# Re-ordered start-up of a hand-synchronised attention, scan and experts kernel: kernel-power chain, weight splits, first-batch normalised input, and the early slots of the static plan

A Trainium2 kernel in raw Bass, reviewed for correctness before it was run.

## The reference

~~~python
import numpy as np
import jax
import jax.numpy as jnp
def _softmax(x, axis=-1):
    return jax.nn.softmax(x, axis=axis)
def _gelu(x):
    return jax.nn.gelu(x, approximate=True)
def _silu(x):
    return jax.nn.silu(x)
def _sigmoid(x):
    return jax.nn.sigmoid(x)
def _layernorm(x, axis=-1, eps=1e-05):
    m = jnp.mean(x, axis=axis, keepdims=True)
    v = jnp.var(x, axis=axis, keepdims=True)
    return (x - m) / jnp.sqrt(v + eps)
def _scatter_add(tgt, idx, src, axis=0):
    return tgt.at[idx].add(src)
def _segment_sum(src, seg, n):
    return jax.ops.segment_sum(src, seg, n)
kernel_name = 'mk_prb_d1_jaxref_r4_78d7f6'
def setup_inputs(seed: int=0):
    np.random.seed(seed)
    _w = jnp.asarray
    def _L0_attn_setup():
        import jax, jax.numpy as jnp
        import numpy as np
        D_MODEL = 256
        D_STATE = 16
        D_CONV = 4
        EXPAND = 2
        D_INNER = D_MODEL * EXPAND
        B_SZ = 2
        SEQ = 1024
        key = jax.random.key(seed)
        ks = jax.random.split(key, 11)
        rn = lambda i, shape, scale=1.0: jax.random.normal(ks[i], shape, jnp.float32) * scale
        return {'x': rn(0, (B_SZ, SEQ, D_MODEL)), 'W_in': rn(1, (D_MODEL, D_INNER), D_MODEL ** (-0.5)), 'b_in': rn(2, (D_INNER,), 0.01), 'conv_w': rn(3, (D_INNER, 1, D_CONV), 0.1), 'conv_b': rn(4, (D_INNER,), 0.01), 'A': rn(5, (D_STATE, D_STATE), 0.1), 'Bp': rn(6, (D_STATE,)), 'Cp': rn(7, (D_STATE,)), 'Dp': rn(8, (1,)), 'W_out': rn(9, (D_INNER, D_MODEL), D_INNER ** (-0.5)), 'b_out': rn(10, (D_MODEL,), 0.01)}
    _L0_attn_in = _L0_attn_setup()
    def _L0_ffn_setup():
        import jax, jax.numpy as jnp
        import numpy as np
        NUM_HEADS = 16
        TOP_K = 2
        key = jax.random.key(seed)
        ks = jax.random.split(key, 5)
        B, S, D, E = (4, 512, 256, 8)
        scale = 0.02
        return {'x': jax.random.normal(ks[0], (B, S, D), dtype=jnp.float32), 'W_qkv': jax.random.normal(ks[1], (D, 3 * D), dtype=jnp.float32) * scale, 'b_qkv': jnp.zeros((3 * D,), dtype=jnp.float32), 'W_gate': jax.random.normal(ks[2], (D, E), dtype=jnp.float32) * scale, 'b_gate': jnp.zeros((E,), dtype=jnp.float32), 'W_experts': jax.random.normal(ks[3], (E, D, D), dtype=jnp.float32) * scale, 'b_experts': jnp.zeros((E, D), dtype=jnp.float32)}
    _L0_ffn_in = _L0_ffn_setup()
    _d = {'L0_attn_x': _L0_attn_in['x'], 'L0_attn_W_in': _L0_attn_in['W_in'], 'L0_attn_b_in': _L0_attn_in['b_in'], 'L0_attn_conv_w': _L0_attn_in['conv_w'], 'L0_attn_conv_b': _L0_attn_in['conv_b'], 'L0_attn_A': _L0_attn_in['A'], 'L0_attn_Bp': _L0_attn_in['Bp'], 'L0_attn_Cp': _L0_attn_in['Cp'], 'L0_attn_Dp': _L0_attn_in['Dp'], 'L0_attn_W_out': _L0_attn_in['W_out'], 'L0_attn_b_out': _L0_attn_in['b_out'], 'L0_ffn_W_qkv': _L0_ffn_in['W_qkv'], 'L0_ffn_b_qkv': _L0_ffn_in['b_qkv'], 'L0_ffn_W_gate': _L0_ffn_in['W_gate'], 'L0_ffn_b_gate': _L0_ffn_in['b_gate'], 'L0_ffn_W_experts': _L0_ffn_in['W_experts'], 'L0_ffn_b_experts': _L0_ffn_in['b_experts']}
    _x0 = _d['L0_attn_x']
    _d['L0_attn_x'] = jax.random.normal(jax.random.fold_in(jax.random.key(seed), 1), (8, 512, 256), dtype=_x0.dtype)
    del _x0
    return _d
def reference(L0_attn_x, L0_attn_W_in, L0_attn_b_in, L0_attn_conv_w, L0_attn_conv_b, L0_attn_A, L0_attn_Bp, L0_attn_Cp, L0_attn_Dp, L0_attn_W_out, L0_attn_b_out, L0_ffn_W_qkv, L0_ffn_b_qkv, L0_ffn_W_gate, L0_ffn_b_gate, L0_ffn_W_experts, L0_ffn_b_experts):
    def _L0_attn_ref(x, W_in, b_in, conv_w, conv_b, A, Bp, Cp, Dp, W_out, b_out):
        import jax, jax.numpy as jnp
        import numpy as np
        D_MODEL = 256
        D_STATE = 16
        D_CONV = 4
        EXPAND = 2
        D_INNER = D_MODEL * EXPAND
        B_SZ = 2
        SEQ = 1024
        Bsz, S, _ = x.shape
        d_inner = W_in.shape[1]
        u = x @ W_in + b_in
        u = u.transpose(0, 2, 1)
        u = jax.lax.conv_general_dilated(u, conv_w, window_strides=(1,), padding=[(D_CONV - 1, 0)], dimension_numbers=('NCH', 'OIH', 'NCH'), feature_group_count=d_inner) + conv_b[None, :, None]
        u = u.transpose(0, 2, 1)
        At = jnp.tanh(A)
        def step(h, u_t):
            h = jnp.einsum('ij,bdj->bdi', At, h) + u_t[..., None] * Bp
            y = jnp.einsum('j,bdj->bd', Cp, h) + Dp[0] * u_t
            return (h, y)
        h0 = jnp.zeros((Bsz, d_inner, Bp.shape[0]), x.dtype)
        _, ys = jax.lax.scan(step, h0, u.transpose(1, 0, 2))
        y = jax.nn.silu(ys.transpose(1, 0, 2))
        return y @ W_out + b_out
    def _L0_ffn_ref(x, W_qkv, b_qkv, W_gate, b_gate, W_experts, b_experts):
        import jax, jax.numpy as jnp
        import numpy as np
        NUM_HEADS = 16
        TOP_K = 2
        B, S, D = x.shape
        H = NUM_HEADS
        hd = D // H
        E = W_gate.shape[-1]
        qkv = (x @ W_qkv + b_qkv).reshape(B, S, 3, H, hd)
        q, k, v = (qkv[:, :, 0], qkv[:, :, 1], qkv[:, :, 2])
        attn = jnp.einsum('bqhd,bkhd->bhqk', q, k) / jnp.sqrt(jnp.asarray(hd, x.dtype))
        attn = jax.nn.softmax(attn, axis=-1)
        attn_out = jnp.einsum('bhqk,bkhd->bqhd', attn, v).reshape(B, S, D)
        gate = jax.nn.softmax(x @ W_gate + b_gate, axis=-1)
        top_g, top_i = jax.lax.top_k(gate, TOP_K)
        combine = jnp.sum(jax.nn.one_hot(top_i, E, dtype=x.dtype) * top_g[..., None], axis=2)
        expert_out = jnp.einsum('bsd,edf->bsef', x, W_experts) + b_experts
        moe_out = jnp.einsum('bsef,bse->bsf', expert_out, combine)
        return attn_out + moe_out
    x = L0_attn_x
    xn = _layernorm(x, axis=-1)
    x = x + _L0_attn_ref(xn, L0_attn_W_in, L0_attn_b_in, L0_attn_conv_w, L0_attn_conv_b, L0_attn_A, L0_attn_Bp, L0_attn_Cp, L0_attn_Dp, L0_attn_W_out, L0_attn_b_out) + _L0_ffn_ref(xn, L0_ffn_W_qkv, L0_ffn_b_qkv, L0_ffn_W_gate, L0_ffn_b_gate, L0_ffn_W_experts, L0_ffn_b_experts)
    return x
_drawn_inputs = setup_inputs
def setup_inputs(seed=0):
    import zlib
    import numpy as np
    out = dict(_drawn_inputs(seed))
    spreads = {'L0_ffn_b_qkv': (0.0, 0.1),
     'L0_ffn_b_gate': (0.0, 0.273),
     'L0_ffn_b_experts': (0.0, 0.361)}
    factors = {'L0_attn_b_in': 8.0, 'L0_attn_b_out': 6.082, 'L0_ffn_W_qkv': 4.433}
    for name, (base, spread) in spreads.items():
        noise = np.random.default_rng([zlib.crc32(name.encode()), seed]).standard_normal(out[name].shape)
        drawn = base * np.exp(spread * noise) if base else spread * noise
        out[name] = jnp.asarray(drawn.astype(out[name].dtype))
    for name, factor in factors.items():
        out[name] = (out[name] * factor).astype(out[name].dtype)
    return out
~~~

## The kernel before

This version passed the check below.

Parts that the change does not touch are left out, as marked.

~~~python
from collections import namedtuple
from contextlib import ExitStack
import concourse.bass as bass
from concourse import mybir
F32 = mybir.dt.float32
F32R = mybir.dt.float32r
ALU = mybir.AluOpType
ACT = mybir.ActivationFunctionType
AX = mybir.AxisListType
NB = 8
NG = 4 * NB
STEPS = 8 * NG
LAG = 11
END = STEPS + LAG + 5
FREE = STEPS - LAG + 1
NP = 5
NM = 4
W_QK, W_VG, W_E0, W_E1, W_IN, W_OUT, W_E2, W_E3, W_Q0 = range(9)
W_E = (W_E0, W_E1, W_E2, W_E3)
Unit = namedtuple("Unit", "kind b i t read bank use frees item before")
COST = {"T": 0.45, "V": 0.75, "Q": 1.42, "Z": 2.05, "Y": 1.42, "C": 0.45, "M": 1.42, "O": 1.5, "B": 0.25, "D": 1.42,
        "X": 0.15, "P": 0.45}
VECTOR = {"T": {1: 0.7}, "V": {1: 0.2}, "Q": {1: 0.8}, "Z": {1: 1.4}, "P": {1: 0.7}, "X": {1: 0.3},
          "Y": {2: 1.1, 3: 1.1, 4: 1.1, 5: 1.1, 6: 0.85}}
WANTED = {("T", i): -30 for i in range(2)}
WANTED.update({("V", i): -30 for i in range(4)})
WANTED.update({("Z", i): -20 for i in range(2)})
WANTED.update({("Q", i): -30 for i in range(4)})
WANTED.update({("Y", i): 4 * i - 8 for i in range(4)})
WANTED.update({("M", i): 2 * i for i in range(16)})
WANTED.update({("O", i): i // 2 * 8 + 6 + i % 2 * 2 for i in range(4)})
WANTED.update({("C", 0): -12, ("B", 0): -10, ("B", 1): -10, ("B", 2): -10, ("B", 3): -10})
FIRST = {-1: [("T", 0), ("T", 1), ("D", 0), ("D", 1), ("D", 2), ("D", 3)], 0: [("V", 0), ("V", 1), ("V", 2), ("V", 3)],
         1: [("Q", 0), ("Q", 1)]}
def values_at(t):
    m, rest = divmod(t - LAG - 4, 4)
    return (2 * m, 2 * m + 1) if rest == 0 and 0 <= m < STEPS // 4 else ()
def plan():
    steps = {t: [] for t in range(-2, END + 1)}
    at, xh, ln = {}, {0: -1}, {0: -1, 1: 5}
    for t, row in FIRST.items():
        steps[t] = [(k, 0, i) for k, i in row]
        at.update({u: t for u in steps[t]})
    todo = [(k, b, i) for b in range(NB) for k, i in WANTED if b == 0 or k != "B"]
    steps[STEPS + LAG - 1] = [("M", NB - 1, 15)]
    at["M", NB - 1, 15] = STEPS + LAG - 1
    todo = sorted((u for u in todo if u not in at), key=lambda u: 32 * u[1] + WANTED[u[0], u[2]])
    vector = [1.25 * (0 <= t < STEPS) for t in range(END + 40)]
    def load(kind, b, i, t):
        for k, us in VECTOR.get(kind, {}).items():
            vector[t + k] += us
        if (kind, i) == ("V", 3):
            for k in (3, 4, 5, 6):
                vector[t + k] += 0.6
    def after(key, k):
        return at[key] + k if key in at else END
    def soonest(kind, b, i):
        if kind == "T":
            return max([ln.get(b, END) + 5, 9] + [after(("M", b - 2, n), 1) for n in range(16) if b >= 2])
        if kind == "V":
            return max(after(("T", b, 1), 2), 32 * b - 18 if b > 1 else 0)
        if kind == "Q":
            return max(after(("T", b, 1), 1), 32 * b - 10 if i < 2 else 32 * b + 6 if b else 7)
        if kind == "B":
            return 5
        if kind == "Z":
            return max(xh[b] + 5, 4) if b in xh else END
        if kind == "Y":
            t = after(("Z", b, 1), 1) if i == 0 else after(("Y", b, i - 1), 4)
            return max(t, after(("B", 0, 3), 1)) if b == 0 else t
        if kind in "CM":
            return after(("V", b, 3), 8 if kind == "M" else 9)
        return max(after(("Y", b, i // 2 * 2 + 1), 9), after(("C", b, 0), 1))
    def fixed(t):
        pairs = (0 <= t < STEPS) + (LAG <= t < STEPS + LAG)
        return 0.43 * pairs + 0.8 * len(values_at(t))
    last, spent = STEPS + LAG - 4, 0.0
    for t in range(END):
        row = steps[t]
        left = sum(COST[u[0]] for u in todo) + sum(fixed(n) + (COST["X"] + COST["P"]) / 8 for n in range(t, last))
        share = left / max(last - t, 1)
        spent = min(spent, 1.0) + share + 0.7 * max(vector[t] - share, 0.0) - fixed(t) - sum(COST[u[0]] for u in row)
        for u in row:
            load(*u, t)
        g, rest = divmod(t - 8, 8)
        if rest == 0 and 0 <= g < NG:
            row.append(("X", g // 4, g))
            load(*row[-1], t)
            spent -= COST["X"]
        g, rest = divmod(t - LAG - 10, 8)
        if rest == 0 and 0 <= g < NG:
            row.append(("P", g // 4, g))
            load(*row[-1], t)
            spent -= COST["P"]
        bare = fixed(t) < 1.5 and not any(COST[u[0]] > 0.5 for u in row)
        while not values_at(t) and t != STEPS + LAG - 2:
            k = next((k for k, u in enumerate(todo) if soonest(*u) <= t and not (u[0] == "Z" and values_at(t + 1))), None)
            if k is None or spent < COST[todo[k][0]] / 2 - 1.2 * bare or len(row) > 2 and todo[k][0] != "B":
                break
            bare = False
            u = todo.pop(k)
            row.append(u)
            at[u] = t
            spent -= COST[u[0]]
            if u[0] == "Z":
                u = "Z", u[1], 1
                todo.remove(u)
                steps[t + 1].append(u)
                at[u] = t + 1
                break
            load(*u, t)
            if u[0] == "Y" and u[2] == 3:
                xh[u[1] + 1] = max(ln[u[1] + 1] + 5, t + 1)
                ln[u[1] + 2] = max(32 * u[1] + 64 - 29, xh[u[1] + 1] + 1)
                for k, us in ((0, 1.2), (1, 1.2), (3, 0.85), (4, 0.85)):
                    vector[ln[u[1] + 2] + k] += us
    assert not todo, todo
    for b in range(NB):
        assert max(at["Q", b, 0], at["Q", b, 1]) < 32 * b - 5 + 7 * (b == 0)
        assert max(at["Q", b, 2], at["Q", b, 3]) < 32 * b + 11
        assert b == 0 or at["C", b - 1, 0] < at["V", b, 3] + 6
        assert b < 2 or at["M", b - 2, 15] < at["V", b, 3] + 6
        assert b == 0 or xh[b - 1] + 4 < ln[b] + 5 and at["T", b - 1, 1] < ln[b] + 3
    units, n, item, uses, frees, held = {}, 0, 0, [0] * 3, [0] * 3, [None] * 3
    used, free = [-9] * 3, [-9] * 3
    for t, row in steps.items():
        units[t] = []
        for k, (kind, b, i) in enumerate(row):
# ... lines 129 to 131 left out
            uses[bank] += 1
            frees[bank] += kind not in "MO"
            u = Unit(kind, b, i, t, t + (k == len(row) - 1), bank, uses[bank], frees[bank], item, held[bank])
            if kind == "Z":
                assert i == 1 or u.read == t + 1
                free[bank] = END if i == 0 else t
                if i == 1:
                    free[units[t - 1][-1].bank] = t
            item += 2 * (kind in "MO")
            held[bank] = u
            units[t].append(u)
    return units, xh, ln
AT, XH, LN = plan()
UNIT = {(u.kind, u.b, u.i): u for units in AT.values() for u in units}
KRYLOV = {("T", 1): (2, 3), ("D", 0): (4,), ("D", 1): (5,), ("D", 2): (6,), ("D", 3): (7,)}
GATE = [("m", "DVE", 0), ("s", "POOL", 0), ("e", "ACT", 1), ("z", "DVE", 2), ("r", "DVE", 2), ("g", "POOL", 2),
        ("x0", "DVE", 3), ("q0", "DVE", 3), ("w0", "POOL", 3), ("y0", "DVE", 4), ("k0", "DVE", 4), ("d", "DVE", 4),
        ("x1", "DVE", 4), ("q1", "DVE", 4), ("w1", "POOL", 4), ("y1", "DVE", 5), ("k1", "DVE", 5), ("t", "POOL", 5),
        ("c", "POOL", 5), ("h0", "POOL", 5), ("h1", "POOL", 5), ("l", "DVE", 6)]
ON = {name: on for name, on, _ in GATE}
def gate_at(t, engine):
    for b in range(NB):
        for name, on, late in GATE:
            if on == engine and UNIT["V", b, 3].t + 1 + late == t:
                yield b, name
def early(t):
    return AT[t - 1][-1:] if t - 1 in AT else []
def late(t):
    return AT[t][:-1] if t in AT else []
def store_at(b):
    return max(UNIT["P", b, 4 * b + 3].read + 1, UNIT["M", b, 15].read + 2, UNIT["O", b, 3].read + 2)
def gate_count(b, name):
    mine = [n for n, on, _ in GATE if on == ON[name]]
# ... lines 165 to 167 left out
def program(nc, x, wqk, bqk, wqk0, bqk0, wvg, bv, bg, win, bin_, cw, cwt, cb, A, AT_, Bp, Cp, Dp, wout, bout, wexp, bexp, out):
    ctx = ExitStack()
    with ctx:
        def sb(name, shape, dt=F32):
            return ctx.enter_context(nc.sbuf_tensor(name, shape, dt))
        def sem(name):
            return ctx.enter_context(nc.semaphore(name))
        def F(ap):
            return ap.bitcast(F32)
        PS = [ctx.enter_context(nc.psum_tensor(f"PS{i}", [128, 512], F32)) for i in range(4)]
        OB, FB = PS[0], PS[1:4]
        SB = ctx.enter_context(nc.psum_tensor("SB", [128, 2, 512], F32))
        TB = ctx.enter_context(nc.psum_tensor("TB", [128, 2, 512], F32))
# ... lines 181 to 184 left out
        with ExitStack() as start:
            raw2 = start.enter_context(nc.sbuf_tensor("raw2", [128, 2, 512], F32))
            raw3 = start.enter_context(nc.sbuf_tensor("raw3", [128, 2, 512], F32))
            tiny = start.enter_context(nc.sbuf_tensor("tiny", [128, 4, 512], F32))
            kprow = start.enter_context(nc.sbuf_tensor("kprow", [128, 768], F32))
            halves = start.enter_context(nc.sbuf_tensor("halves", [128, 2, 256], F32R))
            sst = start.enter_context(nc.sbuf_tensor("sst", [128, 512], F32R))
# ... lines 192 to 212 left out
        V = sb("V", [128, 2, 4, 16, 17])
# ... lines 214 to 241 left out
        G = sb("G", [128, 6, 4, 8])
# ... lines 243 to 365 left out
        def _(e):
# ... lines 367 to 373 left out
            def unit(u):
# ... lines 375 to 393 left out
                elif u.kind == "V":
                    if i == 0:
                        e.wait_ge(*freed("T", b, 1))
                        if b == 0:
                            e.wait_ge(s_lo[W_VG], 1)
                    ts = slice(128 * i, 128 * i + 128)
                    ins = three(P[:, 0:264], [((xTh[b % 2][:, f, ts], xTl[b % 2][:, f, ts]), (wvh[:, f, :], wvl[:, f, :]))
                                              for f in range(2)])
                elif u.kind == "Q":
                    half, w = divmod(i, 2)
                    if i == 0:
                        e.wait_ge(*freed("T", b, 1))
                        if b == 0:
                            e.wait_ge(s_lo[W_QK], 1)
                    cs = slice(128 * (2 * w + half), 128 * (2 * w + half) + 128)
                    ins = three(P[:, :], [((wqkh[:, f, cs], wqkl[:, f, cs]), (xTh[b % 2][:, f, :], xTl[b % 2][:, f, :]))
# ... lines 410 to 417 left out
                elif u.kind == "Z":
                    if i == 0:
                        e.wait_ge(s_xl, 4 * b + 4)
                        if b == 0:
                            e.wait_ge(s_Rl, 1)
# ... lines 423 to 428 left out
                elif u.kind == "Y":
                    if i == 0:
                        e.wait_ge(*freed("Z", b, 1))
                        if b == 0:
                            e.wait_ge(s_lo[W_IN], 1)
                    ds = slice(128 * i, 128 * i + 128)
                    ins = three(P[:, :], [((winh[:, f, ds], winl[:, f, ds]), (zh[:, f, :], zl[:, f, :]))
# ... lines 436 to 469 left out
            def krylov(s):
                P = TB[:, s % 2, :]
# ... lines 472 to 513 left out
            def values(m):
# ... lines 515 to 522 left out
                    if g % 4 == 0:
                        e.wait_ge(s_V, 4 * (g // 4) + 4)
                for j in range(4):
                    ins = e.matmul(OB[32 * j:32 * j + 17, :], V[:, g // 4 % 2, a, 4 * (g % 4) + j, :],
                                   Pt[:, (2 * m + j % 2) % NP, j // 2, :], start=(a == 0), stop=(a == 3))
                ins.then_inc(s_PV, 1)
            def idle_turns(n):
                for _ in range(n):
                    e.matmul(OB[:, 0:128], ident[:, :], ident[:, :], start=True, stop=True)
            e.wait_ge(s_id, 2)
            e.wait_ge(s_init, 1)
            idle_turns(16)
            for s in range(2):
                krylov(s)
                idle_turns(2)
            for t in range(-1, END):
                if 0 <= t < STEPS:
                    score(t)
                if LAG <= t < STEPS + LAG:
                    turned(t - LAG)
                for m in values_at(t):
                    values(m)
                for u in AT[t]:
                    unit(u)
                    if t == -1:
                        for s in KRYLOV.get((u.kind, u.i), ()):
                            krylov(s)
                            idle_turns(3 * (u.kind == "T"))
                    if t == 0 and (u.kind, u.i) == ("V", 0):
                        krylov(8)
                    if t == 0 and (u.kind, u.i) == ("V", 1):
                        e.wait_ge(s_kv, 17)
                        e.wait_ge(s_ct, 4)
                        e.matmul(TB[:, 1, :], ct, V0[:, :], start=True, stop=True).then_inc(s_kr, 1)
                if 0 <= t < 8 and not AT[t]:
                    idle_turns(4)
        @block.scalar
        def _(e):
            def split(w):
                stg, src, hi, lo, sc = stages[w]
                e.wait_ge(s_w[w], 16)
                e.activation(hi, stg, ACT.Copy, scale=sc).then_inc(s_hi[w], 1)
            def mt_copy(item, P, scale=None):
                if item >= NM:
                    e.wait_ge(s_mt, item - NM + 1)
                elif item == 0:
                    e.wait_ge(s_lo[W_QK], 1)
                if scale is None:
                    return e.copy(mt[:, item % NM, :], P)
                return e.activation(mt[:, item % NM, :], P, ACT.Copy, scale=scale)
            def unit(u):
                P, b, i = FB[u.bank], u.b, u.i
                if u.kind == "P" or u.kind == "Z" and i == 0:
                    return
                e.wait_ge(s_full[u.bank], u.use)
# ... lines 578 to 581 left out
                elif u.kind == "T":
                    if b == 1 and i == 0:
                        e.wait_ge(s_lo[W_E2], 1)
                        e.wait_ge(s_lo[W_E3], 1)
                    e.copy(xTh[b % 2][:, i, :], P[:, :]).then_inc(s_xTh, 1)
                elif u.kind == "V":
                    if b >= 2 and i == 0:
                        e.wait_ge(s_PV, 16 * (b - 1))
                    e.copy(V[:, b % 2, i, :, 0:16], P[:, 0:256].rearrange("p (h d) -> p h d", h=16)).then_inc(s_V, 1)
# ... lines 591 to 635 left out
                elif u.kind == "B":
                    if i == 0:
                        e.wait_ge(s_lo[W_E0], 1)
                        e.wait_ge(s_lo[W_E1], 1)
                    e.copy(Bt[:, i, :], P[:, :]).then_inc(s_free[u.bank], 1)
            def tanh(b, d):
# ... lines 642 to 648 left out
            def y_hi(b, d):
# ... lines 650 to 654 left out
                e.copy(yh[:, d, :], th[:, :]).then_inc(s_yh, 1)
            def x_hi(b, a):
                e.wait_ge(s_xn, 4 * b + a + 1)
                if b and a == 0:
                    e.wait_ge(*full("Y", b - 1, 3))
                e.copy(xhn[:, a, :], xn[:, a, :]).then_inc(s_xh, 1)
            def krylov(s):
                P = TB[:, s % 2, :]
                m = 1 << s
                e.wait_ge(s_kx, s + 1)
                if s < 8:
                    e.copy(Pm[:, (s + 1) % 2, :], P[0:17, 256:290]).then_inc(s_kv, 1)
                e.copy(V0[:, m:2 * m], P[0:17, 0:m]).then_inc(s_kv, 1)
            def at_start(t):
                if t == 0:
                    split(W_E0)
                elif t == 1:
                    e.wait_ge(s_bw, 2)
                    e.copy(bst, bwr).then_inc(s_wh, 1)
                    split(W_E1)
                elif t == 2:
                    e.wait_ge(s_rr[0], 64)
                    e.wait_ge(s_rr[1], 64)
                    e.copy(Rh[:, :], Rraw).then_inc(s_Rh, 1)
                    e.wait_ge(s_srs, 48)
                    e.copy(sst[0:68, :], sraw).then_inc(s_sh, 1)
                elif t == 3:
                    split(W_IN)
                elif t == 4:
                    split(W_E2)
                elif t == 5:
                    split(W_E3)
                elif t == 8:
                    e.wait_ge(s_br, 48)
                    e.copy(bhi, braw).then_inc(s_bh, 1)
                elif t == 12:
                    split(W_OUT)
            for i in (C_A, C_AT):
                e.dma_start(*small[i]).then_inc(s_c[i], 16)
            e.wait_ge(s_kz, 5)
            for i in (C_BP, C_CR):
                e.dma_start(*small[i]).then_inc(s_c[i], 16)
            e.dma_start(stages[W_Q0][0], kp_rows(wqk0)).then_inc(s_w[W_Q0], 16)
            for i in (C_CC, C_D0, C_CP, C_DP):
                e.dma_start(*small[i]).then_inc(s_c[i], 16)
            e.dma_start(stages[W_VG][0], kp_rows(wvg)).then_inc(s_w[W_VG], 16)
            e.wait_ge(s_c[C_A], 16)
            e.wait_ge(s_c[C_AT], 16)
            for k in range(2):
                e.activation(Pm[0:16, 0, 17 * k:17 * k + 16], am[:, k, :], ACT.Tanh).then_inc(s_pm0, 1)
            for s in range(2):
                krylov(s)
            split(W_Q0)
            for t in range(-1, END + 1):
                for u in early(t):
                    unit(u)
                    for s in KRYLOV.get((u.kind, u.i), ()) if t == 0 else ():
                        krylov(s)
                T = t - LAG
                if 0 <= T < STEPS:
                    e.wait_ge(s_ST, T + 1)
                    if T >= NP:
                        e.wait_ge(s_PV, (T - NP) // 2 + 1)
                    elif T < 3:
                        e.wait_ge(s_lo[(W_Q0, W_VG, W_IN)[T]], 1)
                    e.activation(Pt[:, T % NP, :, :], turned_bank(T)[:, :, :], ACT.Exp, scale=0.25).then_inc(s_ex, 1)
                g, rest = divmod(t - LAG - 8, 8)
                if rest == 0 and 0 <= g < NG:
                    e.wait_ge(s_PV, 4 * g + 4)
                    if g:
                        e.wait_ge(*full("P", (g - 1) // 4, g - 1))
                    else:
                        e.wait_ge(s_kr, 1)
                    e.copy(ot[:, :], OB[:, :]).then_inc(s_ot, 1)
                for u in late(t):
                    unit(u)
                    if t == -1:
                        for s in KRYLOV.get((u.kind, u.i), ()):
                            krylov(s)
                        if (u.kind, u.i) == ("T", 1):
                            split(W_VG)
                            split(W_QK)
                    if t == 0 and (u.kind, u.i) == ("V", 0):
                        krylov(8)
                    if t == 0 and (u.kind, u.i) == ("V", 1):
                        e.wait_ge(s_kr, 1)
                        e.wait_ge(s_id, 3)
                        e.copy(kp[:, 256:768], TB[:, 1, :]).then_inc(s_kp, 1)
                        e.wait_ge(s_kp, 1)
                        e.wait_ge(s_c[C_DP], 16)
                        for p in (slice(0, 32), slice(64, 96)):
                            e.activation(kp[p, 256:257], kp[p, 256:257], ACT.Identity,
                                         bias=dpc[p, :]).then_inc(s_kp, 1)
                        e.wait_ge(s_kp, 3)
                        for k in range(4, 8):
                            shifted_rows(e, k, s_rr[1])
                for b, d in y_read(t - 6):
                    y_hi(b, d)
                for b, d in y_read(t - 4):
                    tanh(b, d)
                for b in range(NB):
                    if 0 <= t - XH[b] < 4:
                        x_hi(b, t - XH[b])
                for b, name in gate_at(t, "ACT"):
                    e.wait_ge(*gate_done(b, "s"))
                    e.activation(G[:, 1, :, :], G[:, 0, :, :], ACT.Exp).then_inc(s_gate["ACT"], 1)
                at_start(t)
        @block.vector
        def _(e):
            def split(w):
                stg, src, hi, lo, sc = stages[w]
                e.wait_ge(s_hi[w], 1)
                if w == W_OUT:
                    for a in range(4):
                        e.scalar_tensor_tensor(out=lo[:, a, :], in0=stg[:, a, :], scalar=sc, in1=F(hi)[:, a, :],
                                               op0=ALU.mult, op1=ALU.subtract).then_inc(s_lo[w], 1)
                else:
                    e.tensor_tensor(lo, stg, F(hi), ALU.subtract).then_inc(s_lo[w], 1)
            def conv(b, d, s):
                y, v, n = ys[:, d % 2, :], uc[:, d % 2, :], 4 * b + d
# ... lines 775 to 791 left out
            def unit(u):
                P, b, i = FB[u.bank], u.b, u.i
                if u.kind == "X":
                    e.wait_ge(s_mh, i + 1)
                    ins = e.tensor_tensor(ml[:, :], P[0:16, 0:128], F(mh[:, :]), ALU.subtract)
                elif u.kind == "P":
                    return normalise(i)
# ... lines 799 to 815 left out
                elif u.kind == "Z" and i == 1:
                    for f in range(2):
                        v = UNIT["Z", b, f]
                        e.wait_ge(s_zh, 2 * b + f + 1)
                        e.tensor_tensor(zl[:, f, :], FB[v.bank][:, :], F(zh[:, f, :]),
                                        ALU.subtract).then_inc(s_free[v.bank], 1)
                    return
                elif u.kind == "D":
# ... lines 824 to 849 left out
            def gate(b, name):
                def bc(v):
                    return v.unsqueeze(2).to_broadcast([128, 4, 8])
                def after(*names):
                    for k in names:
                        e.wait_ge(*gate_done(b, k))
# ... lines 856 to 866 left out
                elif name[0] == "x":
                    after(*(("g",) if name == "x0" else ("d", "q0")))
                    ins = e.tensor_reduce(g4[:, 3, :], G[:, src, :, :], AX.X, ALU.max)
                elif name[0] == "q":
                    after("x" + name[1])
                    ins = e.tensor_tensor(G[:, 3, :, :], G[:, src, :, :], bc(g4[:, 3, :]), ALU.is_ge)
                elif name[0] == "y":
                    after("w" + name[1])
                    ins = e.tensor_reduce(g4[:, 4, :], G[:, 3, :, :], AX.X, ALU.max)
                elif name[0] == "k":
                    after("y" + name[1])
                    ins = e.tensor_tensor(G[:, 4 + int(name[1]), :, :], G[:, 3, :, :], bc(g4[:, 4, :]), ALU.is_equal)
                elif name == "d":
                    after("k0")
                    ins = e.scalar_tensor_tensor(out=G[:, 0, :, :], in0=G[:, 4, :, :], scalar=-2.0, in1=G[:, 2, :, :],
                                                 op0=ALU.mult, op1=ALU.add)
                else:
                    after("h0", "h1")
                    if b == 0:
                        e.wait_ge(s_init, 4)
                    ins = e.tensor_tensor(cst[:, :, 20:28], cpad[:, b % 2, :, :], F(cst[:, :, 0:8]), ALU.subtract)
                ins.then_inc(s_gate["DVE"], 1)
            def layer_norm(b, k):
# ... lines 890 to 899 left out
                    e.wait_ge(s_ag, 4 * b + 4)
                    e.tensor_scalar(ve[:, :], mv[:, :, 1], 1e-5, None, ALU.add).then_inc(s_ve, 1)
                if 5 <= k < 9:
                    a = k - 5
                    if a == 0:
                        e.wait_ge(s_rs, b + 1)
                        if b:
                            e.wait_ge(s_xl, 4 * b)
                            e.wait_ge(*full("T", b - 1, 1))
                    e.tensor_scalar(xn[:, a, :], acc[:, b % 3, a, :], mv[:, a, 0:1], rs[:, a:a + 1], ALU.subtract,
                                    ALU.mult).then_inc(s_xn, 1)
            def at_start(t):
                if t == 2:
                    e.wait_ge(s_Rh, 1)
                    e.tensor_tensor(Rl[:, :], Rraw, F(Rh[:, :]), ALU.subtract).then_inc(s_Rl, 1)
                elif t == 3:
                    split(W_IN)
                    e.wait_ge(s_wh, 1)
                    e.tensor_tensor(bst[64:68, :], bwr[64:68, :], F(bst[64:68, :]), ALU.subtract).then_inc(s_sl, 1)
                    e.wait_ge(s_sh, 1)
                    e.tensor_tensor(sst[32:36, :], sraw[32:36, :], F(sst[32:36, :]), ALU.subtract).then_inc(s_sl, 1)
                elif t == 8:
                    e.wait_ge(s_bh, 1)
                    e.tensor_tensor(blo, braw, F(bhi), ALU.subtract).then_inc(s_bl, 1)
                elif t == 13:
                    split(W_OUT)
            def largest(t):
                g, a, jj = t // 8, t % 8 // 2, t % 2
                e.wait_ge(s_S, t + 1)
                if t % 8 == 0 and g >= 2:
                    e.wait_ge(*full("X", (g - 2) // 4, g - 2))
                e.tensor_reduce(mx[:, g % 2, 0:2, 4 * jj + a], SB[:, :, :], AX.X, ALU.max).then_inc(s_mx, 1)
            e.memset(Pm[:, 0, :], 0.0).then_inc(s_kz, 1)
            e.memset(V0[:, 0:1], 0.0).then_inc(s_kz, 1)
# ... lines 934 to 940 left out
            e.memset(F(be[:, :]), 0.0).then_inc(s_init, 1)
            e.wait_ge(s_init, 2)
            e.memset(F(cst[:, :, 0:28]), 1.0).then_inc(s_init, 1)
            e.memset(mx[:, :, :, :], 0.0).then_inc(s_init, 1)
            for k in range(9):
                layer_norm(0, k)
            split(W_Q0)
            for t in range(-1, END + 1):
                if t == 0:
                    unit(UNIT["D", 0, 3])
                if 0 <= t < STEPS:
                    largest(t)
                for s in (3, 2, 1, 0):
                    for b, d in y_read(t - s - 1):
                        conv(b, d, s)
                for u in early(t):
                    if u.kind != "D":
                        unit(u)
                for u in late(t):
                    unit(u)
                    if t == -1 and (u.kind, u.i) == ("T", 1):
                        split(W_VG)
                for b, d in y_read(t - 5):
                    e.wait_ge(s_th, 4 * b + d + 1)
                    e.scalar_tensor_tensor(out=th[:, :], in0=th[:, :], scalar=1.0, in1=ys[:, d % 2, :], op0=ALU.add,
                                           op1=ALU.mult).then_inc(s_y, 1)
                for b, name in gate_at(t, "DVE"):
                    gate(b, name)
                for b in range(1, NB):
                    if t - LN[b] in (0, 1):
                        layer_norm(b, 2 * (t - LN[b]))
# ... lines 972 to 975 left out
                at_start(t)
            e.wait_ge(*freed("P", NB - 1, NG - 1))
            e.wait_ge(s_mt, max(UNIT["O", NB - 1, 3].item, UNIT["M", NB - 1, 15].item) + 2)
            v = acc[:, (NB - 1) % 3, :, 192:256]
            e.tensor_tensor(v, v, at[:, :].rearrange("p (a c) -> p a c", a=4), ALU.add).then_inc(s_last, 1)
        @block.gpsimd
        def _(e):
# ... lines 983 to 994 left out
            def add_attention(g):
# ... lines 996 to 998 left out
                for a in range(4):
                    acc_settled(b, a)
                e.tensor_tensor(v, v, at[:, :].rearrange("p (a c) -> p a c", a=4), ALU.add).then_inc(s_ad, 1)
                for a in range(4):
                    last[b, a] = s_ad, g + 1
            def gate(b, name):
# ... lines 1005 to 1008 left out
                if name == "s":
                    e.wait_ge(*gate_done(b, "m"))
                    ins = e.tensor_tensor(G[:, 0, :, :], G[:, 0, :, :], bc(g4[:, 0, :]), ALU.subtract)
                elif name == "g":
                    e.wait_ge(*gate_done(b, "r"))
# ... lines 1014 to 1033 left out
                    ins = e.tensor_copy(c2[:, :, int(name[1]), 0:8], cpad[:, b % 2, :, :])
                ins.then_inc(s_gate["POOL"], 1)
            def split(w):
                stg, src, hi, lo, sc = stages[w]
                e.wait_ge(s_hi[w], 1)
                e.tensor_tensor(lo, stg, F(hi), ALU.subtract).then_inc(s_lo[w], 1)
            def unit(u):
                if u.kind in "MO":
                    for k in range(2):
                        grow(u.item + k, u.b, u.i % 4 if u.kind == "M" else 2 * (u.i % 2) + k)
                elif u.kind == "P" and u.i < NG - 1:
                    add_attention(u.i)
            e.memset(mhalf[:, :], -0.5).then_inc(s_hp, 1)
            e.memset(ident[:, :], 0.0).then_inc(s_id, 1)
            e.wait_ge(s_id, 1)
            e.affine_select(out=ident[:, :], in_=ident[:, :], compare_op=ALU.not_equal, fill=1.0, base=0,
                            pattern=[[-1, 128]], channel_multiplier=1).then_inc(s_id, 1)
            e.wait_ge(s_id, 2)
            e.memset(tiny[0:68, :, :], 0.0).then_inc(s_tz, 1)
            e.memset(kp, 0.0).then_inc(s_id, 1)
            e.wait_ge(s_id, 3)
            for h in range(2):
                e.memset(F(kst[64 * h + 32:64 * h + 64, 0, :, :]), -1.0).then_inc(s_pad, 1)
                e.wait_ge(s_pad, h + 1)
            e.wait_ge(s_ve, 1)
# ... lines 1059 to 1067 left out
            for r in (1, 2):
                for h in range(2):
                    e.memset(F(kst[64 * h + 32:64 * h + 64, r, :, :]), -1.0).then_inc(s_pad, 1)
                    e.wait_ge(s_pad, 2 * r + h + 1)
            for k in range(8):
                e.memset(wr[:, k:k + 1], float(8 - k)).then_inc(s_wr, 1)
            e.memset(V[:, :, :, :, 16:17], 1.0).then_inc(s_pc, 1)
            split(W_QK)
            e.wait_ge(s_bt, 144)
            e.tensor_tensor(bwr, bwr, binr, ALU.mult).then_inc(s_bw, 1)
            e.wait_ge(s_bw, 1)
            e.tensor_tensor(bwr, bwr, cbr, ALU.add).then_inc(s_bw, 1)
            for t in range(-1, END + 1):
                for b in range(NB):
                    a = t - XH[b] - 1
                    if 0 <= a < 4:
                        e.wait_ge(s_xh, 4 * b + a + 1)
                        e.tensor_tensor(xln[:, a, :], xn[:, a, :], F(xhn[:, a, :]), ALU.subtract).then_inc(s_xl, 1)
                for u in early(t) + late(t):
                    unit(u)
                for b, name in gate_at(t, "POOL"):
                    gate(b, name)
                for b in range(1, NB):
                    if t == LN[b] + 2:
                        e.wait_ge(s_ve, b + 1)
                        e.wait_ge(s_xn, 4 * b)
                        e.tensor_tensor(rs[:, :], ve[:, :], mhalf[:, :], ALU.pow).then_inc(s_rs, 1)
                if t == 1:
                    split(W_E0)
                elif t == 2:
                    split(W_E1)
                elif t == 4:
                    split(W_E2)
                elif t == 5:
                    split(W_E3)
                for b, d in y_read(t - 6):
                    e.wait_ge(s_yh, 4 * b + d + 1)
                    if b == 0 and d < 2:
                        e.wait_ge(*full("B", 0, 3))
                        e.wait_ge(s_be, 48)
                    e.tensor_tensor(yl[:, d, :], th[:, :], F(yh[:, d, :]), ALU.subtract).then_inc(s_yl, 1)
        @block.sync
        def _(e):
# ... lines 1111 to 1125 left out
            def store(b):
                if b < NB - 1:
                    e.wait_ge(s_ad, 4 * b + 4)
                else:
                    e.wait_ge(s_ad, 4 * b + 3)
                    e.wait_ge(s_last, 1)
                e.wait_ge(s_mt, max(UNIT["O", b, 3].item, UNIT["M", b, 15].item) + 2)
                e.dma_start(out[b].rearrange("(a p) d -> p a d", p=128), acc[:, b % 3, :, :]).then_inc(s_out, 16)
            for a in range(4):
                e.dma_start(acc[:, 0, a, :], x[0, 128 * a:128 * a + 128, :]).then_inc(s_x0[a], 16)
            for i in (C_BQ0, C_BQ, C_BG, C_CW):
                load_const(i)
            load_w(W_QK)
            load_w(W_E0)
            load_w(W_E1)
            e.wait_ge(s_tz, 1)
            for p in (0, 32, 64):
# ... lines 1143 to 1156 left out
            for t in range(0, END + 2):
# ... lines 1158 to 1171 left out
                for b in range(NB):
                    if t == store_at(b):
                        store(b)
                        if b + 3 < NB:
                            e.wait_ge(s_out, 16 * b + 16)
                            load_x(b + 3)
            e.wait_ge(s_out, 16 * NB)
def kernel(**inputs):
    import numpy as _np
# ... lines 1181 to 1216 left out
    for name, a in lay.items():
        a = _np.ascontiguousarray(a)
        arrays[f"in_{name}"] = a
        args.append(nc.dram_tensor(f"in_{name}", a.shape, _mybir.dt.from_np(a.dtype), kind="ExternalInput").ap())
    o = nc.dram_tensor("out_0", (8, 512, 256), _mybir.dt.float32, kind="ExternalOutput").ap()
# ... lines 1222 to 1225 left out
~~~

## The change

The change shortens the prologue before the steady loop. The doubling chain `krylov` is spread one step later, so that the first transposes and the `D` projections start sooner. The high and low halves of the first batch's normalised input are produced during the `D` units and ahead of the Pool loop, and `Rh` is built before the expert weight splits. The plan gets matching earliest times: `Q` 2 at 5, `B` at 6, and the second batch's layer norm at 7.

~~~diff
--- before.py
+++ after.py
@@ -36,9 +36,9 @@
     m, rest = divmod(t - LAG - 4, 4)
     return (2 * m, 2 * m + 1) if rest == 0 and 0 <= m < STEPS // 4 else ()
 def plan():
     steps = {t: [] for t in range(-2, END + 1)}
-    at, xh, ln = {}, {0: -1}, {0: -1, 1: 5}
+    at, xh, ln = {}, {0: -1}, {0: -1, 1: 7}
     for t, row in FIRST.items():
         steps[t] = [(k, 0, i) for k, i in row]
         at.update({u: t for u in steps[t]})
     todo = [(k, b, i) for b in range(NB) for k, i in WANTED if b == 0 or k != "B"]
@@ -59,11 +59,11 @@
             return max([ln.get(b, END) + 5, 9] + [after(("M", b - 2, n), 1) for n in range(16) if b >= 2])
         if kind == "V":
             return max(after(("T", b, 1), 2), 32 * b - 18 if b > 1 else 0)
         if kind == "Q":
-            return max(after(("T", b, 1), 1), 32 * b - 10 if i < 2 else 32 * b + 6 if b else 7)
+            return max(after(("T", b, 1), 1), 32 * b - 10 if i < 2 else 32 * b + 6 if b else 5 if i == 2 else 7)
         if kind == "B":
-            return 5
+            return 6
         if kind == "Z":
             return max(xh[b] + 5, 4) if b in xh else END
         if kind == "Y":
             t = after(("Z", b, 1), 1) if i == 0 else after(("Y", b, i - 1), 4)
@@ -142,9 +142,9 @@
             units[t].append(u)
     return units, xh, ln
 AT, XH, LN = plan()
 UNIT = {(u.kind, u.b, u.i): u for units in AT.values() for u in units}
-KRYLOV = {("T", 1): (2, 3), ("D", 0): (4,), ("D", 1): (5,), ("D", 2): (6,), ("D", 3): (7,)}
+KRYLOV = {("T", 1): (1, 2), ("D", 0): (3,), ("D", 1): (4,), ("D", 2): (5,), ("D", 3): (6,)}
 GATE = [("m", "DVE", 0), ("s", "POOL", 0), ("e", "ACT", 1), ("z", "DVE", 2), ("r", "DVE", 2), ("g", "POOL", 2),
         ("x0", "DVE", 3), ("q0", "DVE", 3), ("w0", "POOL", 3), ("y0", "DVE", 4), ("k0", "DVE", 4), ("d", "DVE", 4),
         ("x1", "DVE", 4), ("q1", "DVE", 4), ("w1", "POOL", 4), ("y1", "DVE", 5), ("k1", "DVE", 5), ("t", "POOL", 5),
         ("c", "POOL", 5), ("h0", "POOL", 5), ("h1", "POOL", 5), ("l", "DVE", 6)]
@@ -531,11 +531,10 @@
                     e.matmul(OB[:, 0:128], ident[:, :], ident[:, :], start=True, stop=True)
             e.wait_ge(s_id, 2)
             e.wait_ge(s_init, 1)
             idle_turns(16)
-            for s in range(2):
-                krylov(s)
-                idle_turns(2)
+            krylov(0)
+            idle_turns(2)
             for t in range(-1, END):
                 if 0 <= t < STEPS:
                     score(t)
                 if LAG <= t < STEPS + LAG:
@@ -547,16 +546,16 @@
                     if t == -1:
                         for s in KRYLOV.get((u.kind, u.i), ()):
                             krylov(s)
                             idle_turns(3 * (u.kind == "T"))
-                    if t == 0 and (u.kind, u.i) == ("V", 0):
-                        krylov(8)
-                    if t == 0 and (u.kind, u.i) == ("V", 1):
+                    if t == 0 and u.kind == "V" and u.i < 2:
+                        krylov(7 + u.i)
+                    if t == 0 and (u.kind, u.i) == ("V", 2):
                         e.wait_ge(s_kv, 17)
                         e.wait_ge(s_ct, 4)
                         e.matmul(TB[:, 1, :], ct, V0[:, :], start=True, stop=True).then_inc(s_kr, 1)
-                if 0 <= t < 8 and not AT[t]:
-                    idle_turns(4)
+                if 0 <= t < 4 and not AT[t]:
+                    idle_turns(6)
         @block.scalar
         def _(e):
             def split(w):
                 stg, src, hi, lo, sc = stages[w]
@@ -665,18 +664,17 @@
                 if s < 8:
                     e.copy(Pm[:, (s + 1) % 2, :], P[0:17, 256:290]).then_inc(s_kv, 1)
                 e.copy(V0[:, m:2 * m], P[0:17, 0:m]).then_inc(s_kv, 1)
             def at_start(t):
-                if t == 0:
-                    split(W_E0)
-                elif t == 1:
+                if t == 1:
                     e.wait_ge(s_bw, 2)
                     e.copy(bst, bwr).then_inc(s_wh, 1)
-                    split(W_E1)
-                elif t == 2:
                     e.wait_ge(s_rr[0], 64)
                     e.wait_ge(s_rr[1], 64)
                     e.copy(Rh[:, :], Rraw).then_inc(s_Rh, 1)
+                    split(W_E0)
+                elif t == 2:
+                    split(W_E1)
                     e.wait_ge(s_srs, 48)
                     e.copy(sst[0:68, :], sraw).then_inc(s_sh, 1)
                 elif t == 3:
                     split(W_IN)
@@ -701,11 +699,10 @@
             e.wait_ge(s_c[C_A], 16)
             e.wait_ge(s_c[C_AT], 16)
             for k in range(2):
                 e.activation(Pm[0:16, 0, 17 * k:17 * k + 16], am[:, k, :], ACT.Tanh).then_inc(s_pm0, 1)
-            for s in range(2):
-                krylov(s)
             split(W_Q0)
+            krylov(0)
             for t in range(-1, END + 1):
                 for u in early(t):
                     unit(u)
                     for s in KRYLOV.get((u.kind, u.i), ()) if t == 0 else ():
@@ -730,14 +727,16 @@
                     unit(u)
                     if t == -1:
                         for s in KRYLOV.get((u.kind, u.i), ()):
                             krylov(s)
-                        if (u.kind, u.i) == ("T", 1):
-                            split(W_VG)
-                            split(W_QK)
-                    if t == 0 and (u.kind, u.i) == ("V", 0):
-                        krylov(8)
-                    if t == 0 and (u.kind, u.i) == ("V", 1):
+                            if u.kind == "T":
+                                split((W_VG, W_QK)[s - 1])
+                        if u.kind == "D" and u.i % 2 == 0:
+                            x_hi(0, u.i)
+                            x_hi(0, u.i + 1)
+                    if t == 0 and u.kind == "V" and u.i < 2:
+                        krylov(7 + u.i)
+                    if t == 0 and (u.kind, u.i) == ("V", 2):
                         e.wait_ge(s_kr, 1)
                         e.wait_ge(s_id, 3)
                         e.copy(kp[:, 256:768], TB[:, 1, :]).then_inc(s_kp, 1)
                         e.wait_ge(s_kp, 1)
@@ -751,9 +750,9 @@
                 for b, d in y_read(t - 6):
                     y_hi(b, d)
                 for b, d in y_read(t - 4):
                     tanh(b, d)
-                for b in range(NB):
+                for b in range(1, NB):
                     if 0 <= t - XH[b] < 4:
                         x_hi(b, t - XH[b])
                 for b, name in gate_at(t, "ACT"):
                     e.wait_ge(*gate_done(b, "s"))
@@ -908,13 +907,12 @@
                             e.wait_ge(*full("T", b - 1, 1))
                     e.tensor_scalar(xn[:, a, :], acc[:, b % 3, a, :], mv[:, a, 0:1], rs[:, a:a + 1], ALU.subtract,
                                     ALU.mult).then_inc(s_xn, 1)
             def at_start(t):
-                if t == 2:
+                if t == 3:
                     e.wait_ge(s_Rh, 1)
                     e.tensor_tensor(Rl[:, :], Rraw, F(Rh[:, :]), ALU.subtract).then_inc(s_Rl, 1)
-                elif t == 3:
-                    split(W_IN)
+                elif t == 4:
                     e.wait_ge(s_wh, 1)
                     e.tensor_tensor(bst[64:68, :], bwr[64:68, :], F(bst[64:68, :]), ALU.subtract).then_inc(s_sl, 1)
                     e.wait_ge(s_sh, 1)
                     e.tensor_tensor(sst[32:36, :], sraw[32:36, :], F(sst[32:36, :]), ALU.subtract).then_inc(s_sl, 1)
@@ -949,8 +947,10 @@
                 if t == 0:
                     unit(UNIT["D", 0, 3])
                 if 0 <= t < STEPS:
                     largest(t)
+                if t == 5:
+                    split(W_IN)
                 for s in (3, 2, 1, 0):
                     for b, d in y_read(t - s - 1):
                         conv(b, d, s)
                 for u in early(t):
@@ -1042,8 +1042,11 @@
                     for k in range(2):
                         grow(u.item + k, u.b, u.i % 4 if u.kind == "M" else 2 * (u.i % 2) + k)
                 elif u.kind == "P" and u.i < NG - 1:
                     add_attention(u.i)
+            def x_lo(b, a):
+                e.wait_ge(s_xh, 4 * b + a + 1)
+                e.tensor_tensor(xln[:, a, :], xn[:, a, :], F(xhn[:, a, :]), ALU.subtract).then_inc(s_xl, 1)
             e.memset(mhalf[:, :], -0.5).then_inc(s_hp, 1)
             e.memset(ident[:, :], 0.0).then_inc(s_id, 1)
             e.wait_ge(s_id, 1)
             e.affine_select(out=ident[:, :], in_=ident[:, :], compare_op=ALU.not_equal, fill=1.0, base=0,
@@ -1076,14 +1079,14 @@
             e.wait_ge(s_bt, 144)
             e.tensor_tensor(bwr, bwr, binr, ALU.mult).then_inc(s_bw, 1)
             e.wait_ge(s_bw, 1)
             e.tensor_tensor(bwr, bwr, cbr, ALU.add).then_inc(s_bw, 1)
+            for a in range(4):
+                x_lo(0, a)
             for t in range(-1, END + 1):
-                for b in range(NB):
-                    a = t - XH[b] - 1
-                    if 0 <= a < 4:
-                        e.wait_ge(s_xh, 4 * b + a + 1)
-                        e.tensor_tensor(xln[:, a, :], xn[:, a, :], F(xhn[:, a, :]), ALU.subtract).then_inc(s_xl, 1)
+                for b in range(1, NB):
+                    if 0 <= t - XH[b] - 1 < 4:
+                        x_lo(b, t - XH[b] - 1)
                 for u in early(t) + late(t):
                     unit(u)
                 for b, name in gate_at(t, "POOL"):
                     gate(b, name)
@@ -1091,11 +1094,11 @@
                     if t == LN[b] + 2:
                         e.wait_ge(s_ve, b + 1)
                         e.wait_ge(s_xn, 4 * b)
                         e.tensor_tensor(rs[:, :], ve[:, :], mhalf[:, :], ALU.pow).then_inc(s_rs, 1)
-                if t == 1:
+                if t == 2:
                     split(W_E0)
-                elif t == 2:
+                elif t == 3:
                     split(W_E1)
                 elif t == 4:
                     split(W_E2)
                 elif t == 5:
~~~

## The check

The check is the build for the chip, then a run in the instruction-level simulator with its race detector on. The run must end, and the outputs must be finite and agree with the reference within bounds. The ways it can end:

A. it passes
B. a data race: two accesses to the same memory (SBUF, PSUM or DRAM) that nothing orders, a PSUM bank conflict among them
C. a semaphore race: a wait that different increments can meet, or an increment or clear that is not ordered with a wait and can change what the wait sees
D. deadlock or hang: instructions wait on each other for ever, whether the build finds the cycle, the simulator stops, or the run times out
E. NaN or inf turns up in an output or on the way
F. wrong values: finite, but they differ from the reference by more than the check allows
G. a read of memory that was never written or still holds another tile's data, or an access out of bounds
H. the build refuses the kernel: no space, an operand or instruction that the hardware rules do not allow, or a check of the builder such as low-precision accumulation
I. the chip stops the program with an error

## The review, before the run

**Krylov chain.** PE now issues 0 before the loop, 1 and 2 after `T` 1, 3 to 6 after `D` 0 to 3, 7 after `V` 0, 8 after `V` 1, and the `ct` product after `V` 2. ACT follows the same order: `D` 3 is last in row -1, so it comes through `early(0)` with step 6. `V` 0 to 2 are all in `late(0)`, so the `V` 2 branch is reached.
- `s_kv` gets 2 × 8 + 1 = 17, which matches `e.wait_ge(s_kv, 17)`.
- No cycle: PE `V` 0 precedes PE step 7, ACT step 7 precedes ACT `V` 1, and ACT step 8 precedes its `V` 2.
- The `ct` product overwrites `TB[:, 1, :]` only after all 17 copies, so ACT is no longer reading that bank.

**First-batch `xhn`/`xln`.** ACT calls `x_hi` for 0, 1 after `D` 0 and 2, 3 after `D` 2, giving four `s_xh` increments. The loop skips batch 0 with `range(1, NB)`, so nothing is counted twice. Each copy waits on `s_xn`, which DVE finishes before its loop. Pool's `x_lo(0, a)` waits for `s_xh` 1 to 4, and PE `Z` waits for `s_xl` 4. Pool posts `s_bw` before blocking there, and the visible path from ACT to `D` 2 needs nothing that Pool does later.

**Split order.**
- `split((W_VG, W_QK)[s - 1])` with s = 1, 2 yields both weights once. DVE and Pool wait on `s_hi`.
- ACT splits E0 and E1 at the ends of t = 1 and 2; Pool follows at 2 and 3. The `B` copies into `Bt`, which wait for `s_lo[W_E0]` and `s_lo[W_E1]`, start at t = 6.
- `W_IN`: ACT at the end of t = 3, DVE at t = 5 after `largest(5)`. PE `Y` 0 and the exp at T = 2 both wait explicitly.
- `Rh` at ACT t = 1, `Rl` at DVE t = 3, first `Z` at t = 4 behind `s_Rl`.
- DVE posts its `s_sl` work at the end of t = 4, and `B` cannot be placed before t = 6.

**Gate interleaving.** Pool `s` is at t = 1, ACT `e` at 2, DVE `z`, `r` and Pool `g` at 3. The delayed splits of Pool stand after the gates in each step, and they and DVE's `split(W_IN)` look only at earlier ACT steps, so no loop forms.

**Plan, worked through.** The share is about 2.73. Rows come out as t = 4: `Z0`; t = 5: `Z1, Q2`; t = 6: `B0`..`B3`; t = 7: `Q3, Y0`; t = 8: `X, M0, M1`.
- `Z0` is last in its row, so its read assertion holds. `Q` 3 at 7 is below 11.
- `T` of batch 1 lands at 12, and `Y` at about 7, 11, 16, 20, so `XH[1]` is near 21 against `LN[2]` = 35. The ring assertions keep their margin.
- Row 8 matches the old plan.

**Banks.** At t = 6 the four `B` units reuse the banks of `Z0`, `Z1` and `Q2`. Those are released by ACT/DVE work of steps 5 and 6 that waits on nothing later than `score(6)`, which PE issues before `B0`. Increments of `s_free` from ACT (`B`, `Y` and `C`) and DVE (others) are separated by PE's wait on the previous holder.

**Layer norm 1.** Pool's `rs` moves to t = 9, behind the `grow` of `M1`. DVE needs it at t = 10 and the chain behind it ends at t ≤ 9. Later batches already run in this pattern.

**Numerics and reads.** The operations and operands are the same; only order moves.

**Least trusted.** ACT now blocks on `s_rr[0]` at the end of t = 1, before `split(W_E0)`. This is safe only if SP's omitted code issues its shifted rows without waiting on an E0 or E1 split. Staging aliases of the `start` buffers and the `Q` stage guard are also out of view. The visible aliases of the weight staging all carry explicit `s_lo` waits, and `Q` 2 at 32b+6 already ran ahead of the next group's scores, so its guard cannot rest on them.

Chances: A 83%, B 5%, C 2%, D 5%, E 1%, F 1%, G 1%, H 2%, I 0%.

Forecast: A

## The result

The version passed the check. It also gave the right result on a Trainium2 chip.

## Which parts matter

Each of these was run through the same check:

- the change without its part at lines 40 to 65 (from `at, xh, ln = {}, {0: -1}, {0: -1, 1: 5}`) of the kernel before: passed the check
- the change without its part at lines 146 to 553 (from `KRYLOV = {("T", 1): (2, 3), ("D", 0): (4,), ("D", 1): (5,), ("D", 2): `) of the kernel before: was refused by the build ("IndexError: tuple index out of range /   line 1226, in kernel: program(nc, *args, o) /   line 559, in program: @block.scalar")
- the change without its part at lines 1046 to 1097 (from `e.memset(mhalf[:, :], -0.5).then_inc(s_hp, 1)`) of the kernel before: passed the check

## Why

The run passed, and the chip gave the right result. The visible lines below explain why it holds; apart from the refused build, the slips described were not run.

**Chain and its table.** PE and ACT must walk steps 0 to 8 in the same order. Both read the same table, `KRYLOV = {("T", 1): (1, 2), ("D", 0): (3,), ...}`. Step 0 stands before the loop on both, and steps 7 and 8 hang on `krylov(7 + u.i)` in both. ACT increments `s_kv` twice for each of steps 0 to 7 and once for step 8, so 17. PE's `e.wait_ge(s_kv, 17)` therefore comes after the chain's last copy out of `TB`, and only then does the `ct` product write `TB[:, 1, :]`.

ACT's splits are tied to the same table through `split((W_VG, W_QK)[s - 1])`. With (1, 2) the indices are 0 and 1. The run with the old table and the old PE part gave steps (2, 3), and 3 - 1 is past the end of the pair. The build answered "IndexError: tuple index out of range". What PE and ACT would have done at run time in that mix is not shown.

**Which unit carries the last chain work.** Row 0 is `V` 0 to 3, and `V` 3, as the last of its row, is read through `early(1)`. The new branch tests `("V", 2)`, which lies in `late(0)`, so ACT does issue `shifted_rows(e, k, s_rr[1])` for k = 4 to 7 before `at_start(1)`. Had the test named `V` 3, that branch in the `late` loop would never have been taken, and the DMAs that ACT's later `e.wait_ge(s_rr[1], 64)` counts on would never have been issued.

**First-batch halves.** ACT calls `x_hi` for 0 and 1 after `D` 0, and for 2 and 3 after `D` 2: four increments of `s_xh`. Pool's `x_lo(0, a)` waits for 1 to 4, and PE's first `Z` waits on `e.wait_ge(s_xl, 4 * b + 4)`. ACT's loop now starts at `range(1, NB)`. Left at `range(NB)`, with `XH[0]` at -1, it would have copied batch 0 again at t = -1 to 2. Then `s_xh` would stand at 8, and Pool's waits for batch 1, which are 5 to 8, would already be met before batch 1 was copied.

The run without the Pool part put the low halves back into Pool's loop, and Pool's E0 and E1 splits back to steps 1 and 2, and passed. Pool's new place is thus not needed for correctness; `s_xh` and `s_xl` order either place.

**Moved splits.** The waits shown are on semaphores that the moved work posts, not on a step number. DVE's `split(W_IN)` waits on `s_hi`, and both `Y` 0 and the exp at `T` = 2 wait on `s_lo[W_IN]`. `Rl` waits on `s_Rh`, and the first `Z` on `s_Rl`. ACT's `B` copies wait on `s_lo[W_E0]` and `s_lo[W_E1]`. Each wait named here looks back to an earlier step of the other engine (ACT's E0 at 1, Pool's at 2), so these waits close no ring among themselves.

**Plan.** The run with the old starting times passed, with the new engine order kept. The new times are therefore not what makes the version correct, and the old ones do not break it.

**Not settled.** The ACT and DVE parts were never taken out alone, so their lines were only seen working together. The bodies of PE's chain and of SP's loop are left out, so what they wait for is not shown; the pass shows only that the whole ran. No schedule was printed, so the exact rows are not confirmed.

## On a chip

The version was also run on a Trainium2 chip and was right, so the usual gap is closed for that run only. A simulator pass alone leaves silicon timing open. Nothing shown says how many chip runs were made or how the start-up timing varies between them.

## The review in hindsight

The forecast was right. The steps that decided it were the count of 17 on `s_kv`, the reading that `V` 2 is still in `late(0)`, and the four `s_xh` increments against Pool's waits. "`split((W_VG, W_QK)[s - 1])` with s = 1, 2 yields both weights once" was also the right thing to check: the refused run shows that this index depends on the table.

The place named as least trusted, ACT blocking on `s_rr[0]` before `split(W_E0)`, rests on SP lines that are left out. The pass closes that doubt for this version, since the wait was in the code that ran.

One real weakness is that the review leaned on a hand-worked schedule ("The share is about 2.73" and the rows that follow) which no run prints. The run with the old starting times also passed, so the pass did not depend on the new times; the visible ordering rests on the explicit semaphore waits. The weak step cost nothing here.

## What to carry to other kernels

When a start-up sequence is re-ordered across engines, check each shared table against every index computed from it: here the new index used with the old table was refused by the build. Recount the increments of each semaphore against its waits, above all where work moves out of a loop and the loop's first trip must drop it. Where consumers wait on the data itself, an engine's work may move and still be ordered, but each wait must be checked again for a ring and each buffer for reuse too early: here, taking out the plan part or the Pool part left the check passing.
